# A change to a kernel

A Trainium2 kernel in raw Bass. Each change is traced through the code before it is run; then its result is given, and at the end why.

## The inputs

From the reference program:

~~~python
kernel_name = 'mk_adj_resnorm_d4_adj_r2_2b3fbe'
~~~

The reference program's inputs, by name, type and shape:

~~~text
x: float32 [2048, 128]
adj: float32 [2048, 2048]
L0_gnn_gat_W: float32 [3, 128, 128]
L0_gnn_gat_a: float32 [3, 256, 1]
L0_gnn_edge_Wih: float32 [384, 128]
L0_gnn_edge_Whh: float32 [384, 128]
L0_gnn_edge_bih: float32 [384]
L0_gnn_edge_bhh: float32 [384]
L0_gnn_node_Wih: float32 [384, 128]
L0_gnn_node_Whh: float32 [384, 128]
L0_gnn_node_bih: float32 [384]
L0_gnn_node_bhh: float32 [384]
L1_gnn_neigh_W: float32 [128, 128]
L1_gnn_lin_W: float32 [128, 256]
L2_gnn_weight: float32 [128, 128]
L2_gnn_a_l: float32 [128]
L2_gnn_a_r: float32 [128]
L2_gnn_b: float32 [128]
L3_gnn_gcn_w: float32 [128, 128]
L3_gnn_gcn_b: float32 [128]
L3_gnn_ln_g: float32 [128]
L3_gnn_ln_b: float32 [128]
L3_gnn_w_in: float32 [128, 512]
L3_gnn_conv_w: float32 [256, 4]
L3_gnn_conv_b: float32 [256]
L3_gnn_w_xp: float32 [256, 40]
L3_gnn_w_dt: float32 [8, 256]
L3_gnn_b_dt: float32 [256]
L3_gnn_A_log: float32 [256, 16]
L3_gnn_D_skip: float32 [256]
L3_gnn_w_out: float32 [256, 128]
~~~

## The kernel

This version passes the check below. Parts that the changes do not touch are left out, as marked.

~~~python
from contextlib import ExitStack
import numpy as np
import concourse.bass as bass
from concourse import mybir
ALU = mybir.AluOpType
ACT = mybir.ActivationFunctionType
AXL = mybir.AxisListType
F32 = mybir.dt.float32
BF16 = mybir.dt.bfloat16
I32 = mybir.dt.int32
P = 128
N = 2048
NT = N // P
CH = 512
NCH = N // CH
HEADS = 3
ROWS = 1 + 2 * 3 * HEADS
MASKED = 9.0e15
DI = 2
STATES = 16
DTR = 8
TAPS = 4
PAD = 4
# ... lines 24 to 30 left out
BIGW = QT0 + 4 * CH
# ... lines 32 to 38 left out
def gnn_program(nc, t, out):
    ctx = ExitStack()
    with ctx:
        ctx.enter_context(nc.allow_non_contiguous_dma(reason="small weight vectors, laid out once"))
        def sb(name, shape, dt=F32):
            return ctx.enter_context(nc.sbuf_tensor(name, shape, dt))
        def sem(name):
            return ctx.enter_context(nc.semaphore(name))
        big = sb("big", [P, BIGW])
        PS = ctx.enter_context(nc.psum_tensor("PS", [P, 8, CH], F32))
        at_dram = nc.dram_tensor("at_dram", (N, N), F32, kind="Internal").ap()
        e_dram = nc.dram_tensor("e_dram", (6, N), F32, kind="Internal").ap()
        b_dram = nc.dram_tensor("b_dram", (NCH, STATES, CH), F32, kind="Internal").ap()
        ns = sb("ns", [P, N])
        es = sb("es", [P, N])
        wt = sb("wt", [P, 15, P])
# ... lines 55 to 73 left out
        mv = sb("mv", [P, NT, 2])
        rstd = sb("rstd", [P, NT])
# ... lines 76 to 90 left out
        def region(at, words):
            return big[:, at:at + words]
        X = region(X0, N).rearrange("p (t f) -> p t f", f=P)
        XT = region(XT0, N)
        AT = region(0, NT * N).rearrange("p (t i) -> p t i", i=N)
        SC = region(SC0, 4 * N)
# ... lines 97 to 135 left out
        var_ready, std_ready, x_ready = sem("var_ready"), sem("std_ready"), sem("x_ready")
# ... lines 137 to 150 left out
        a_mm, a_ev, g_mm, g_ev, h_ready, ht_mm, ht_ev = (sem("a_mm"), sem("a_ev"), sem("g_mm"), sem("g_ev"), sem("h_ready"),
                                                         sem("ht_mm"), sem("ht_ev"))
        conv_mm, u_ready, zp_mm, zg_ready = sem("conv_mm"), sem("u_ready"), sem("zp_mm"), sem("zg_ready")
        dbc_mm, dbc_ev, piece_ev, sub_mm = sem("dbc_mm"), sem("dbc_ev"), sem("piece_ev"), sem("sub_mm")
        dt_mm, sp_abs, sp_exp, sp_ln, dt_ready, du_ready = (sem("dt_mm"), sem("sp_abs"), sem("sp_exp"), sem("sp_ln"),
                                                            sem("dt_ready"), sem("du_ready"))
        b_out, b_in = sem("b_out"), [sem("b_in0"), sem("b_in1")]
        da_ready, dbu_ready, scan_done, state_saved = sem("da_ready"), sem("dbu_ready"), sem("scan_done"), sem("state_saved")
        c_mm, cc_ready, hcd_ready, hcp_ready = sem("c_mm"), sem("cc_ready"), sem("hcd_ready"), sem("hcp_ready")
        h_var, h_log, h_root, o_var, o_log, o_root = (sem("h_var"), sem("h_log"), sem("h_root"), sem("o_var"), sem("o_log"),
                                                      sem("o_root"))
        skip_mm, y_mm, y_done, yg_ready, o_mm, o_added = (sem("skip_mm"), sem("y_mm"), sem("y_done"), sem("yg_ready"),
                                                          sem("o_mm"), sem("o_added"))
        block = ctx.enter_context(nc.Block())
        def transpose_into(bank, col, src):
            return nc.tensor.transpose(PS[:, bank, col:col + P], src, ident[:])
        H1, AHT = SC[:, 0:N], SC[:, N:2 * N]
# ... lines 168 to 172 left out
        w_out, gcn_b, ones_row = wt[:, 7:9, :], wt[0:1, 9, :], wt[0:1, 10, :]
        def strip(c, j, n=1):
            return AT[:, j:j + n, c * CH:(c + 1) * CH]
        sc_pairs = [SC[:, k * 2 * CH:(k + 1) * 2 * CH].rearrange("p (b t) -> p b t", b=DI) for k in range(8)]
        hs, hc, dbu = sc_pairs[0:3], sc_pairs[3:5], sc_pairs[5:8]
        cwb = SC[:, 14 * CH:16 * CH].rearrange("p (d k) -> p d k", k=TAPS)
        ahg, cc = XT[:, 0:CH], XT[:, CH:2 * CH]
        hcp = XT[:, 2 * CH:4 * CH].rearrange("p (b t) -> p b t", b=DI)
        u = ns[:, 0:2 * CH].rearrange("p (b t) -> p b t", b=DI)
        wconv = ns[:, 2 * CH:4 * CH].rearrange("p (k d) -> p k d", k=TAPS)
        hT = es
        bb = [strip(0, 0, 4), strip(0, 4, 4)]
        zg, dt_, du = [strip(0, 8, 2), strip(1, 0, 2)], [strip(0, 10, 2), strip(1, 2, 2)], [strip(0, 12, 2), strip(1, 4, 2)]
        pieces = [region(14 * N + CH // 2 * s, CH // 2).bitcast(BF16) for s in range(2)]
        dbc = region(15 * N, CH)
        xo = [strip(1, 6 + c)[:, 0, :].rearrange("p (s f) -> p s f", f=P) for c in range(NCH)]
        ag_tiles = ahg.rearrange("p (s f) -> p s f", f=P)
# ... lines 190 to 192 left out
        STEPS = STATES * NCH
        POOLS = (1, 4, 6)
        def on_pool(k):
            return k % 8 in POOLS and k < STEPS - 3
        def pool_before(k):
            return sum(on_pool(i) for i in range(k))
        def dve_before(k):
            return k - pool_before(k)
        xtiles = X.rearrange("p t f -> p (t f)")
        SPLIT = 1536
        def act_copy(o, i, **kw):
            return nc.scalar.activation(o, i, ACT.Copy, **kw)
        def later_loads(sp):
            sp.dma_start(dgt[:], t["L2_gnn_weight"]).then_inc(w2_in, 16)
            sp.wait_ge(gru_out, 10)
            sp.dma_start(b2b, t["L2_gnn_b"].partition_broadcast(P)).then_inc(b2_in, 16)
            sp.dma_start(gcn_w, t["L3_gnn_gcn_w"]).then_inc(w3_in, 16)
            sp.dma_start(w_in, t["L3_gnn_w_in"].rearrange("k (b m) -> k b m", m=P)).then_inc(w3_in, 16)
# ... lines 211 to 220 left out
            sp.dma_start(w_dt[96 + DTR:97 + DTR, :], t["L3_gnn_b_dt"].rearrange("(o f) -> o f", o=1)).then_inc(w4_in, 16)
            sp.wait_ge(x_ready, 12)
            sp.dma_start(cwb, t["L3_gnn_conv_w"].partition_broadcast(P)).then_inc(cw_in, 16)
            out_tiles = out.rearrange("(t p) f -> p t f", p=P)
            def store(c):
                sp.wait_ge(x_ready, 12 + c + 1 if c < NCH - 1 else 12 + NCH + 1)
                sp.dma_start(out_tiles[:, 4 * c:4 * c + 4, :], xo[c]).then_inc(out_sem, 16)
            for c in range(NCH):
                sp.wait_ge(dbc_ev, c + 1)
                sp.dma_start(b_dram[c], dbc[0:STATES, :]).then_inc(b_out, 16)
                sp.wait_ge(b_out, 16 * (c + 1))
                for r in range(4):
                    group = 4 * c + r
                    if group >= 2:
                        sp.wait_ge(dbu_ready, 4 * group - 4)
                    sp.dma_start(bb[group % 2], b_dram[c, 4 * r:4 * r + 4, :].partition_broadcast(P)).then_inc(b_in[group % 2], 16)
                    if r == 2 and c:
                        store(c - 1)
            store(NCH - 1)
            sp.wait_ge(out_sem, 64)
        def later_pool(pool):
            nc.gpsimd.memset(sel[:], 0.0).then_inc(sel_ready, 1)
            nc.gpsimd.memset(neg[:], 0.0).then_inc(neg_ready, 1)
            for p in range(3):
                pool.wait_ge(sel_ready, p + 1)
                nc.gpsimd.affine_select(out=sel[:], in_=sel[:], compare_op=ALU.not_equal, fill=1.0,
                                        base=-(32 * p + STATES), pattern=[[-1, STATES], [0, P]],
# ... lines 248 to 267 left out
            def make_du(c):
                pool.wait_ge(dt_ready, 2 * c + 2)
                pool.wait_ge(u_ready, 2 * c + 2)
                if c >= 2:
                    pool.wait_ge(dbu_ready, STATES * (c - 1))
                nc.gpsimd.tensor_tensor(du[c % 2], dt_[c % 2], u, ALU.mult).then_inc(du_ready, 1)
            def make_dbu(k):
                c, n = k // STATES, k % STATES
                group = k // 4
                if n == 0:
                    pool.wait_ge(du_ready, c + 1)
                if k % 4 == 0:
                    pool.wait_ge(b_in[group % 2], 16 * (group // 2 + 1))
                if k == 2:
                    pool.wait_ge(wconv_ready, 1)
                if k >= 3:
                    pool.wait_ge(scan_done, 2 * (k - 2))
                nc.gpsimd.tensor_tensor(dbu[k % 3], du[c % 2], bb[group % 2][:, k % 4, :].unsqueeze(1).to_broadcast([P, DI, CH]),
                                        ALU.mult).then_inc(dbu_ready, 1)
            def weigh(k):
                pool.wait_ge(scan_done, 2 * (k + 1))
                pool.wait_ge(cc_ready, pool_before(k + 1))
                if pool_before(k):
                    before = max(i for i in range(k) if on_pool(i))
                    pool.wait_ge(y_mm, before + 1)
                nc.gpsimd.tensor_tensor(hcp, cc.unsqueeze(1).to_broadcast([P, DI, CH]), hs[k % 3],
                                        ALU.mult).then_inc(hcp_ready, 1)
            make_du(0)
            for k in range(3):
# ... lines 297 to 304 left out
        def later_act(act):
# ... lines 306 to 309 left out
            def xt_copy(r, q, bank):
                act.wait_ge(xt_mm, 4 * r + q + 1)
                act_copy(XT[:, q * CH:(q + 1) * CH], PS[:, bank, :]).then_inc(xt_ev, 1)
            def evac(mm, count, dst, q, bank, done):
                act.wait_ge(mm, count)
                act_copy(dst[:, q * CH:(q + 1) * CH], PS[:, bank, :]).then_inc(done, 1)
# ... lines 316 to 380 left out
            for q in range(4):
                root(2, q)
            def a_copy(c, bank):
                act.wait_ge(a_mm, c + 1)
                if c:
                    act.wait_ge(ht_mm, c)
                act_copy(ahg, PS[:, bank, :]).then_inc(a_ev, 1)
            def relu(c, bank):
                act.wait_ge(g_mm, c + 1)
                nc.scalar.activation(ahg, PS[:, bank, :], ACT.Relu).then_inc(g_ev, 1)
            def inverse_root(ready, count, first, tiles, step, done):
                act.wait_ge(ready, count)
                cols = slice(first, first + tiles)
                nc.scalar.activation(rstd[:, cols], mv[:, cols, 1], ACT.Ln, bias=cst[:, 0:1]).then_inc(step, 1)
                act.wait_ge(step, count)
                nc.scalar.activation(rstd[:, cols], rstd[:, cols], ACT.Exp, scale=-0.5).then_inc(done, 1)
            def ht_copy(c, bank):
                act.wait_ge(ht_mm, c + 1)
                nc.scalar.activation(hT[:, c * CH:(c + 1) * CH], PS[:, bank, :], ACT.Identity, scale=ln_g[:],
                                     bias=ln_b[:]).then_inc(ht_ev, 1)
            def u_out(c, b, bank):
                act.wait_ge(conv_mm, 2 * c + b + 1)
                if c:
                    act.wait_ge(du_ready, c)
                    act.wait_ge(skip_mm, c)
                nc.scalar.activation(u[:, b, :], PS[:, bank, :], ACT.Silu, bias=conv_b[:, b:b + 1]).then_inc(u_ready, 1)
            def z_out(c, b, bank):
                act.wait_ge(zp_mm, 2 * c + b + 1)
                if c >= 2:
                    act.wait_ge(o_mm, c - 1)
                nc.scalar.activation(zg[c % 2][:, b, :], PS[:, bank, :], ACT.Silu).then_inc(zg_ready, 1)
            def dbc_copy(c, bank):
                act.wait_ge(dbc_mm, c + 1)
                act.wait_ge(ones_in_dbc, 1)
                if c:
                    act.wait_ge(b_out, 16 * c)
                    act.wait_ge(dt_mm, 2 * c)
                act_copy(dbc[0:104, :], PS[0:104, bank, :]).then_inc(dbc_ev, 1)
            def piece(c, p, bank):
                if p:
                    act.wait_ge(sub_mm, 2 * c + p)
                elif c >= 2:
                    act.wait_ge(c_mm, STATES * (c - 1))
                act_copy(pieces[c % 2][0:96, :], PS[0:96, bank, :]).then_inc(piece_ev, 1)
            def dt_abs(c, b, bank):
                act.wait_ge(dt_mm, 2 * c + b + 1)
                if c >= 2:
                    act.wait_ge(du_ready, c - 1)
                nc.scalar.activation(dt_[c % 2][:, b, :], PS[:, bank, :], ACT.Abs).then_inc(sp_abs, 1)
            def dt_log(c, b):
                act.wait_ge(sp_abs, 2 * c + b + 1)
                v = dt_[c % 2][:, b, :]
                nc.scalar.activation(v, v, ACT.Exp, scale=-1.0).then_inc(sp_exp, 1)
                act.wait_ge(sp_exp, 2 * c + b + 1)
                nc.scalar.activation(v, v, ACT.Ln, bias=1.0).then_inc(sp_ln, 1)
            def exp_and_log():
                nc.scalar.preload_act_table_set("natural_log_exp_and_others")
            def decay(j):
                k, b = j // 2, j % 2
                c, n = k // STATES, k % STATES
                if n == 0:
                    act.wait_ge(dt_ready, 2 * c + b + 1)
                if j >= 3:
                    act.wait_ge(scan_done, j - 2)
                nc.scalar.activation(PS[:, 5 + j % 3, :], dt_[c % 2][:, b, :], ACT.Exp,
                                     scale=na[:, b, n:n + 1]).then_inc(da_ready, 1)
            def c_copy(k):
                act.wait_ge(c_mm, k + 1)
                act.wait_ge(hcp_ready, pool_before(k))
                act_copy(cc, PS[:, 4, :]).then_inc(cc_ready, 1)
            def save_state(k):
                act.wait_ge(scan_done, 2 * (k + 1))
                act_copy(state[:, k % STATES, :], hs[k % 3][:, :, CH - 1]).then_inc(state_saved, 1)
            a_copy(0, 0)
            relu(0, 2)
            act.wait_ge(h_var, 1)
            nc.scalar.activation(rstd[:, 0:4], mv[:, 0:4, 1], ACT.Sqrt, bias=cst[:, 0:1]).then_inc(h_root, 1)
            act.sem_inc(h_log, 1)
            ht_copy(0, 3)
# ... lines 460 to 470 left out
                dt_log(0, b)
            piece(0, 2, 4)
            a_copy(1, 1)
            def prepare(c, n):
                if n == 0:
                    relu(c, 0)
                elif n == 1:
                    inverse_root(h_var, c + 1, 4 * c, 4, h_log, h_root)
                elif n == 2:
                    ht_copy(c, 0)
                elif n == 5:
                    u_out(c, 0, 0)
                elif n == 6:
                    u_out(c, 1, 1)
                elif n == 7:
                    for b in range(DI):
                        z_out(c, b, b)
                    exp_and_log()
                elif n == 8:
                    dbc_copy(c, 0)
                    piece(c, 0, 0)
                elif n == 9:
                    dt_abs(c, 0, 1)
                    piece(c, 1, 0)
                    dt_log(c, 0)
                elif n == 10:
                    piece(c, 2, 0)
                elif n == 11:
                    dt_abs(c, 1, 0)
                    dt_log(c, 1)
                elif n == 15 and c + 1 < NCH:
                    a_copy(c + 1, 1)
            for j in range(3):
                decay(j)
            for k in range(STEPS):
                c, n = k // STATES, k % STATES
                for j in (2 * k + 3, 2 * k + 4):
                    if j < 2 * STEPS:
                        decay(j)
                if on_pool(k):
                    c_copy(k)
                if c < NCH - 1:
                    save_state(k)
                    prepare(c + 1, n)
                if c and n == 2:
                    inverse_root(o_var, c, 4 * (c - 1), 4, o_log, o_root)
            for half in range(2):
                inverse_root(o_var, NCH + half, 4 * (NCH - 1) + 2 * half, 2, o_log, o_root)
        def later_pe(pe):
            def xt_fill(r, q, bank, src):
                for b in range(4):
                    m = transpose_into(bank, b * P, src[:, 4 * q + b, :])
                m.then_inc(xt_mm, 1)
# ... lines 524 to 559 left out
            def x_transpose(q):
                pe.wait_ge(x_ready, q + 1)
                xt_fill(1, q, 4 + q, X)
            def features(q):
                pe.wait_ge(xt_ev, 4 + q + 1)
                tiles_product(q, 4 + q, XT, wt[:, 12, :], l1_h)
# ... lines 566 to 633 left out
            def a_part(c, bank, first, last):
                for jt in range(first, last):
                    m = nc.tensor.matmul(PS[:, bank, :], X[:, jt, :], AT[:, jt, c * CH:(c + 1) * CH], start=(jt == 0),
                                         stop=(jt == NT - 1))
                if last == NT:
                    m.then_inc(a_mm, 1)
            def gcn(c, bank):
                pe.wait_ge(a_ev, c + 1)
                nc.tensor.matmul(PS[:, bank, :], ones_row, gcn_b.unsqueeze(1).to_broadcast([1, 4, P]), start=True, stop=False)
                for s in range(4):
                    m = nc.tensor.matmul(PS[:, bank, s * P:(s + 1) * P], ahg[:, s * P:(s + 1) * P], gcn_w, start=False,
                                         stop=(s == 3))
                m.then_inc(g_mm, 1)
            def h_fill(c, bank):
                pe.wait_ge(h_ready, c + 1)
                for s in range(4):
                    m = transpose_into(bank, s * P, ag_tiles[:, s, :])
                m.then_inc(ht_mm, 1)
            def conv_part(c, b, bank, shifts):
                pe.wait_ge(ht_ev, c + 1)
                for s in shifts:
                    skip = s if c == 0 else 0
                    m = nc.tensor.matmul(PS[:, bank, skip:CH], wconv[:, TAPS - 1 - s, b * P:(b + 1) * P],
                                         hT[:, c * CH + skip - s:(c + 1) * CH - s], start=(s == 0), stop=(s == TAPS - 1))
                if shifts[-1] == TAPS - 1:
                    m.then_inc(conv_mm, 1)
            def z_product(c, b, bank):
                nc.tensor.matmul(PS[:, bank, :], w_in[:, 2 + b, :], hT[:, c * CH:(c + 1) * CH], start=True,
                                 stop=True).then_inc(zp_mm, 1)
            def dbc_product(c, bank):
                pe.wait_ge(u_ready, 2 * c + 2)
                for b in range(DI):
                    m = nc.tensor.matmul(PS[0:104, bank, :], xps[:, b, :], u[:, b, :], start=(b == 0), stop=(b == 1))
                m.then_inc(dbc_mm, 1)
            def take_off(c, p, bank):
                pe.wait_ge(piece_ev, 3 * c + p + 1)
                nc.tensor.matmul(PS[0:96, bank, :], neg[64 * p:96, :], pieces[c % 2][64 * p:96, :], start=False, stop=True,
                                 skip_group_check=True).then_inc(sub_mm, 1)
            def dt_product(c, b, bank):
                pe.wait_ge(dbc_ev, c + 1)
                nc.tensor.matmul(PS[:, bank, :], w_dt[96:97 + DTR, b * P:(b + 1) * P], dbc[96:97 + DTR, :], start=True,
                                 stop=True).then_inc(dt_mm, 1)
            def out_product(c, bank, half, done):
                for s in half:
                    for b in range(DI):
                        m = nc.tensor.matmul(PS[:, bank, s * P:(s + 1) * P], zg[c % 2][:, b, s * P:(s + 1) * P], w_out[:, b, :],
                                             start=(b == 0), stop=(b == 1))
                m.then_inc(done, 1)
            def spread(k):
                c = k // STATES
                if k % STATES == 0:
                    pe.wait_ge(piece_ev, 3 * (c + 1))
                if k:
                    if on_pool(k - 1):
                        pe.wait_ge(cc_ready, pool_before(k))
                    else:
                        pe.wait_ge(hcd_ready, dve_before(k))
                nc.tensor.matmul(PS[:, 4, :], sel[:, k % STATES, :], pieces[c % 2][0:96, :], start=True,
                                 stop=True).then_inc(c_mm, 1)
            def add_up(k):
                c, n = k // STATES, k % STATES
                if n == 0:
                    if c:
                        pe.wait_ge(y_done, c)
                    for b in range(DI):
                        m = nc.tensor.matmul(PS[:, 2 + b, :], dg[:, b, :], u[:, b, :], start=True, stop=False)
                    m.then_inc(skip_mm, 1)
                if on_pool(k):
                    pe.wait_ge(hcp_ready, pool_before(k + 1))
                    v = hcp
                else:
                    pe.wait_ge(hcd_ready, dve_before(k + 1))
                    v = hc[dve_before(k) % 2]
                for b in range(DI):
                    m = nc.tensor.matmul(PS[:, 2 + b, :], ident[:], v[:, b, :], start=False, stop=(n == STATES - 1))
                m.then_inc(y_mm, 1)
            for q in range(4):
                pe.wait_ge(x_ready, 8 + q + 1)
                a_part(0, 0, 4 * q, 4 * q + 4)
            pe.wait_ge(w3_in, 16 * 9)
# ... lines 714 to 731 left out
            a_part(1, 1, 8, 9)
            take_off(0, 1, 4)
            a_part(1, 1, 9, NT)
            pe.wait_ge(sel_ready, 4)
            pe.wait_ge(zg_ready, 2)
            pe.wait_ge(dg_ready, 1)
            def prepare(c, n):
                if n == 0:
                    gcn(c, 0)
                elif n == 2:
                    h_fill(c, 0)
                elif n == 3:
                    conv_part(c, 0, 0, range(0, 2))
                elif n == 4:
                    conv_part(c, 0, 0, range(2, 4))
                elif n == 5:
                    if c >= 2:
                        pe.wait_ge(o_added, c - 1)
                    conv_part(c, 1, 1, range(0, 2))
                elif n == 6:
                    conv_part(c, 1, 1, range(2, 4))
                    pe.wait_ge(u_ready, 2 * c + 1)
                    z_product(c, 0, 0)
                elif n == 7:
                    pe.wait_ge(u_ready, 2 * c + 2)
                    z_product(c, 1, 1)
                elif n == 8:
                    pe.wait_ge(zg_ready, 2 * c + 1)
                    dbc_product(c, 0)
                elif n == 9:
                    pe.wait_ge(zg_ready, 2 * c + 2)
                    dt_product(c, 0, 1)
                    take_off(c, 0, 0)
                elif n == 10:
                    take_off(c, 1, 0)
                elif n == 11:
                    pe.wait_ge(piece_ev, 3 * (c + 1))
                    dt_product(c, 1, 0)
                if 11 <= n and c + 1 < NCH:
                    if n == 11:
                        pe.wait_ge(dt_ready, 2 * c + 1)
                    cuts = (0, 3, 6, 9, 13, 16)
                    a_part(c + 1, 1, cuts[n - 11], cuts[n - 10])
            for k in range(STEPS):
                c, n = k // STATES, k % STATES
                spread(k)
                if k:
                    add_up(k - 1)
                if c < NCH - 1:
                    prepare(c + 1, n)
                if c and n == 1:
                    pe.wait_ge(yg_ready, c)
                    if c < NCH - 1:
                        pe.wait_ge(a_ev, c + 2)
                    out_product(c - 1, 1, range(4), o_mm)
            add_up(STEPS - 1)
            for half in range(2):
                pe.wait_ge(yg_ready, NCH + half)
                out_product(NCH - 1, half, range(2 * half, 2 * half + 2), o_mm)
        def later_dve(dve, link):
            def norm(k, v, ready, residual):
                def scale(q):
                    dve.wait_ge(std_ready, 4 * k + q + 1)
# ... lines 795 to 817 left out
            def add_bank(q):
                return nc.vector.tensor_tensor(xtiles[:, q * CH:(q + 1) * CH], PS[:, 4 + q, :],
                                               xtiles[:, q * CH:(q + 1) * CH], ALU.add)
# ... lines 821 to 912 left out
            nc.vector.tensor_copy(xps[:, :, 96:104], w_xp[:, :, 0:DTR]).then_inc(xps_ready, 1)
            dve.wait_ge(a_mm, 1)
            nc.vector.memset(dbc[96:97 + DTR], 1.0).then_inc(ones_in_dbc, 1)
            def spread_of(v, first, count, done):
                for i in range(count):
                    m = nc.vector.bn_stats(stats[:, first + i, :], v[:, i, :])
                link(m)
                for i in range(count):
                    m = nc.vector.bn_aggr(mv[:, first + i, :], stats[:, first + i, :])
                m.then_inc(done, 1)
            def rescale(v, first, count, ready):
                for i in range(count):
                    m = nc.vector.tensor_scalar(v[:, i, :], v[:, i, :], mv[:, first + i, 0:1], rstd[:, first + i:first + i + 1],
                                                ALU.subtract, ALU.mult)
                m.then_inc(ready, 1)
            def h_spread(c):
                dve.wait_ge(g_ev, c + 1)
                spread_of(ag_tiles, 4 * c, 4, h_var)
            def h_rescale(c):
                dve.wait_ge(h_root, c + 1)
                rescale(ag_tiles, 4 * c, 4, h_ready)
            def softplus(c, b, bank):
                dve.wait_ge(sp_ln, 2 * c + b + 1)
                v = dt_[c % 2][:, b, :]
                nc.vector.scalar_tensor_tensor(v, PS[:, bank, :], 0.0, v, ALU.max, ALU.add).then_inc(dt_ready, 1)
            def scan(k):
                c, n = k // STATES, k % STATES
                dve.wait_ge(dbu_ready, k + 1)
                if k >= 3:
                    dve.wait_ge(state_saved, min(k - 2, STEPS - STATES))
                    if on_pool(k - 3):
                        dve.wait_ge(hcp_ready, pool_before(k - 2))
                    else:
                        dve.wait_ge(hcd_ready, dve_before(k - 2))
                if c:
                    dve.wait_ge(state_saved, k - STATES + 1)
                for b in range(DI):
                    j = 2 * k + b
                    dve.wait_ge(da_ready, j + 1)
                    nc.vector.tensor_tensor_scan(hs[k % 3][:, b, :], PS[:, 5 + j % 3, :], dbu[k % 3][:, b, :],
                                                 state[:, n, b:b + 1] if c else 0.0, ALU.mult, ALU.add).then_inc(scan_done, 1)
            def weigh(k):
                dve.wait_ge(scan_done, 2 * (k + 1))
                dve.wait_ge(c_mm, k + 1)
                own = dve_before(k)
                if own >= 2:
                    before = [i for i in range(k) if not on_pool(i)][-2]
                    dve.wait_ge(y_mm, before + 1)
                nc.vector.tensor_tensor(hc[own % 2], PS[:, 4, :].unsqueeze(1).to_broadcast([P, DI, CH]), hs[k % 3],
                                        ALU.mult).then_inc(hcd_ready, 1)
            def gated(c, cols, done):
                nc.vector.tensor_tensor(zg[c % 2][:, :, cols], PS[:, 2:4, cols], zg[c % 2][:, :, cols], ALU.mult).then_inc(done, 1)
            def residual(c, bank, first, count, done):
                tile = 4 * c + first
                link(nc.vector.tensor_tensor(xo[c][:, first:first + count, :],
                                             PS[:, bank, first * P:(first + count) * P].rearrange("p (s f) -> p s f", f=P),
                                             X[:, tile:tile + count, :], ALU.add))
            h_spread(0)
            dve.wait_ge(h_root, 1)
            link(nc.vector.reciprocal(rstd[:, 0:4], rstd[:, 0:4]))
            rescale(ag_tiles, 0, 4, h_ready)
            for b in range(DI):
                softplus(0, b, 6 + b)
            scan(0)
            for k in range(STEPS):
                c, n = k // STATES, k % STATES
                if k + 1 < STEPS:
                    scan(k + 1)
                if not on_pool(k):
                    weigh(k)
                if c < NCH - 1:
                    if n == 1:
                        h_spread(c + 1)
                    elif n == 2:
                        h_rescale(c + 1)
                    elif n == 10:
                        softplus(c + 1, 0, 1)
                    elif n == 12:
                        softplus(c + 1, 1, 0)
                if c:
                    if n == 0:
                        dve.wait_ge(y_mm, STATES * c)
                        dve.wait_ge(zg_ready, 2 * c)
                        nc.vector.tensor_tensor(zg[(c - 1) % 2], PS[:, 2:4, :], zg[(c - 1) % 2], ALU.mult).then_inc(yg_ready, 1)
                        dve.wait_ge(yg_ready, c)
                        dve.sem_inc(y_done, 1)
                    elif n == 2:
                        dve.wait_ge(o_mm, c)
                        tile = 4 * (c - 1)
                        nc.vector.tensor_tensor(xo[c - 1], PS[:, 1, :].rearrange("p (s f) -> p s f", f=P), X[:, tile:tile + 4, :],
                                                ALU.add).then_inc(o_added, 1)
                        dve.wait_ge(o_added, c)
                        spread_of(xo[c - 1], tile, 4, o_var)
                    elif n == 3:
                        dve.wait_ge(o_root, c)
                        rescale(xo[c - 1], 4 * (c - 1), 4, x_ready)
            last = NCH - 1
            dve.wait_ge(y_mm, STEPS)
            for half in range(2):
                gated(last, slice(half * CH // 2, (half + 1) * CH // 2), yg_ready)
            for half in range(2):
                dve.wait_ge(o_mm, last + half + 1)
                residual(last, half, 2 * half, 2, o_added)
                spread_of(xo[last][:, 2 * half:2 * half + 2, :], 4 * last + 2 * half, 2, o_var)
            for half in range(2):
                dve.wait_ge(o_root, last + half + 1)
                rescale(xo[last][:, 2 * half:2 * half + 2, :], 4 * last + 2 * half, 2, x_ready)
        @block.sync
        def _(sp):
            sp.dma_start(X, x_tiles).then_inc(x_in, 16)
# ... lines 1023 to 1063 left out
        def _(pool):
            nc.gpsimd.memset(ident[:], 0.0).then_inc(ident_ready, 1)
            nc.gpsimd.memset(cst[:, 0:1], 1e-5).then_inc(ident_ready, 1)
            nc.gpsimd.memset(cst[:, 1:2], 1.0).then_inc(ident_ready, 1)
            nc.gpsimd.memset(smask[:, 0], 0.0).then_inc(ident_ready, 1)
            nc.gpsimd.memset(smask[:, 1], 1.0).then_inc(ident_ready, 1)
            pool.wait_ge(ident_ready, 5)
            nc.gpsimd.affine_select(out=ident[:], in_=ident[:], compare_op=ALU.not_equal, fill=1.0, base=0,
                                    pattern=[[-1, P]], channel_multiplier=1).then_inc(ident_ready, 1)
            nc.gpsimd.memset(comb[0:ROWS], 0.0).then_inc(comb_ready, 1)
            for p in range(3):
                pool.wait_ge(comb_ready, p + 1)
                nc.gpsimd.affine_select(out=comb[0:ROWS], in_=comb[0:ROWS], compare_op=ALU.not_equal, fill=-1.0,
                                        base=-(1 + 3 * p), pattern=[[-9, 2], [-1, 3]],
                                        channel_multiplier=1).then_inc(comb_ready, 1)
            later_pool(pool)
# ... lines 1080 to 1291 left out
            def link(ins):
                count[0] += 1
                ins.then_inc(dch, 1)
                dve.wait_ge(dch, count[0])
# ... lines 1296 to 1446 left out
_INS = ["x", "adj", "L0_gnn_gat_W", "L0_gnn_gat_a", "L0_gnn_edge_Wih", "L0_gnn_edge_Whh", "L0_gnn_edge_bih",
# ... lines 1448 to 1451 left out
def kernel(**inputs):
# ... lines 1453 to 1458 left out
    for name in _INS:
        a = _np.ascontiguousarray(inputs[name])
        arrays[f"in_{name}"] = a
        aps[name] = nc.dram_tensor(f"in_{name}", a.shape, _mybir.dt.from_np(a.dtype), kind="ExternalInput").ap()
    out = nc.dram_tensor("out_x", (N, P), F32, kind="ExternalOutput").ap()
# ... lines 1464 to 1467 left out
~~~

## The check

Each version is built for the chip and then run in the instruction-level simulator with its race detector on. The run must end, and the outputs must be finite and agree with the reference within bounds. A version can fail by a data race, a semaphore race, a deadlock, NaN or inf, wrong values, a read of memory that it has not written, or a refusal by the build. The simulator fills memory that was never written with NaN and refuses most reads of bytes that still belong to an earlier tile.

## Change 1, to the kernel above

~~~diff
--- before.py
+++ after.py
@@ -48,7 +48,7 @@
         PS = ctx.enter_context(nc.psum_tensor("PS", [P, 8, CH], F32))
         at_dram = nc.dram_tensor("at_dram", (N, N), F32, kind="Internal").ap()
         e_dram = nc.dram_tensor("e_dram", (6, N), F32, kind="Internal").ap()
-        b_dram = nc.dram_tensor("b_dram", (NCH, STATES, CH), F32, kind="Internal").ap()
+        b_dram = nc.dram_tensor("b_dram", (NCH, 2 * STATES, CH), F32, kind="Internal").ap()
         ns = sb("ns", [P, N])
         es = sb("es", [P, N])
         wt = sb("wt", [P, 15, P])
@@ -155,8 +155,9 @@
         dt_mm, sp_abs, sp_exp, sp_ln, dt_ready, du_ready = (sem("dt_mm"), sem("sp_abs"), sem("sp_exp"), sem("sp_ln"),
                                                             sem("dt_ready"), sem("du_ready"))
         b_out, b_in = sem("b_out"), [sem("b_in0"), sem("b_in1")]
+        c_in = [sem("c_in%d" % r) for r in range(4)]
         da_ready, dbu_ready, scan_done, state_saved = sem("da_ready"), sem("dbu_ready"), sem("scan_done"), sem("state_saved")
-        c_mm, cc_ready, hcd_ready, hcp_ready = sem("c_mm"), sem("cc_ready"), sem("hcd_ready"), sem("hcp_ready")
+        c_mm, hcd_ready, hcp_ready = sem("c_mm"), sem("hcd_ready"), sem("hcp_ready")
         h_var, h_log, h_root, o_var, o_log, o_root = (sem("h_var"), sem("h_log"), sem("h_root"), sem("o_var"), sem("o_log"),
                                                       sem("o_root"))
         skip_mm, y_mm, y_done, yg_ready, o_mm, o_added = (sem("skip_mm"), sem("y_mm"), sem("y_done"), sem("yg_ready"),
@@ -176,8 +177,9 @@
         sc_pairs = [SC[:, k * 2 * CH:(k + 1) * 2 * CH].rearrange("p (b t) -> p b t", b=DI) for k in range(8)]
         hs, hc, dbu = sc_pairs[0:3], sc_pairs[3:5], sc_pairs[5:8]
         cwb = SC[:, 14 * CH:16 * CH].rearrange("p (d k) -> p d k", k=TAPS)
-        ahg, cc = XT[:, 0:CH], XT[:, CH:2 * CH]
-        hcp = XT[:, 2 * CH:4 * CH].rearrange("p (b t) -> p b t", b=DI)
+        ahg = XT[:, 0:CH]
+        hcp = [XT[:, 2 * CH:4 * CH].rearrange("p (b t) -> p b t", b=DI), strip(1, 14, 2)]
+        cc = [strip(1, 10 + r)[:, 0, :] for r in range(4)]
         u = ns[:, 0:2 * CH].rearrange("p (b t) -> p b t", b=DI)
         wconv = ns[:, 2 * CH:4 * CH].rearrange("p (k d) -> p k d", k=TAPS)
         hT = es
@@ -198,6 +200,11 @@
             return sum(on_pool(i) for i in range(k))
         def dve_before(k):
             return k - pool_before(k)
+        def sums_at(k):
+            return [i for i in (k - 2, k - 1) if 0 <= i < STEPS and on_pool(i) == (i == k - 2)]
+        sum_order = [i for k in range(STEPS + 2) for i in sums_at(k)]
+        def sums_with(k):
+            return sum_order.index(k) + 1
         xtiles = X.rearrange("p t f -> p (t f)")
         SPLIT = 1536
         def act_copy(o, i, **kw):
@@ -227,13 +234,21 @@
                 sp.dma_start(out_tiles[:, 4 * c:4 * c + 4, :], xo[c]).then_inc(out_sem, 16)
             for c in range(NCH):
                 sp.wait_ge(dbc_ev, c + 1)
-                sp.dma_start(b_dram[c], dbc[0:STATES, :]).then_inc(b_out, 16)
+                sp.dma_start(b_dram[c], dbc[0:2 * STATES, :]).then_inc(b_out, 16)
                 sp.wait_ge(b_out, 16 * (c + 1))
+                if c == 0:
+                    sp.wait_ge(a_mm, 2)
                 for r in range(4):
                     group = 4 * c + r
                     if group >= 2:
                         sp.wait_ge(dbu_ready, 4 * group - 4)
                     sp.dma_start(bb[group % 2], b_dram[c, 4 * r:4 * r + 4, :].partition_broadcast(P)).then_inc(b_in[group % 2], 16)
+                    for k in range(4 * group, 4 * group + 4):
+                        if on_pool(k):
+                            p, row = pool_before(k), STATES + k % STATES
+                            if p >= 4:
+                                sp.wait_ge(hcp_ready, p - 3)
+                            sp.dma_start(cc[p % 4], b_dram[c, row].partition_broadcast(P)).then_inc(c_in[p % 4], 16)
                     if r == 2 and c:
                         store(c - 1)
             store(NCH - 1)
@@ -285,12 +300,13 @@
                 nc.gpsimd.tensor_tensor(dbu[k % 3], du[c % 2], bb[group % 2][:, k % 4, :].unsqueeze(1).to_broadcast([P, DI, CH]),
                                         ALU.mult).then_inc(dbu_ready, 1)
             def weigh(k):
+                p = pool_before(k)
                 pool.wait_ge(scan_done, 2 * (k + 1))
-                pool.wait_ge(cc_ready, pool_before(k + 1))
-                if pool_before(k):
-                    before = max(i for i in range(k) if on_pool(i))
-                    pool.wait_ge(y_mm, before + 1)
-                nc.gpsimd.tensor_tensor(hcp, cc.unsqueeze(1).to_broadcast([P, DI, CH]), hs[k % 3],
+                pool.wait_ge(c_in[p % 4], 16 * (p // 4 + 1))
+                if p >= 2:
+                    earlier = [i for i in range(k) if on_pool(i)][p - 2]
+                    pool.wait_ge(y_mm, sums_with(earlier))
+                nc.gpsimd.tensor_tensor(hcp[p % 2], cc[p % 4].unsqueeze(1).to_broadcast([P, DI, CH]), hs[k % 3],
                                         ALU.mult).then_inc(hcp_ready, 1)
             make_du(0)
             for k in range(3):
@@ -387,7 +403,7 @@
                 act_copy(ahg, PS[:, bank, :]).then_inc(a_ev, 1)
             def relu(c, bank):
                 act.wait_ge(g_mm, c + 1)
-                nc.scalar.activation(ahg, PS[:, bank, :], ACT.Relu).then_inc(g_ev, 1)
+                nc.scalar.activation(PS[:, bank, :], PS[:, bank, :], ACT.Relu).then_inc(g_ev, 1)
             def inverse_root(ready, count, first, tiles, step, done):
                 act.wait_ge(ready, count)
                 cols = slice(first, first + tiles)
@@ -444,10 +460,6 @@
                     act.wait_ge(scan_done, j - 2)
                 nc.scalar.activation(PS[:, 5 + j % 3, :], dt_[c % 2][:, b, :], ACT.Exp,
                                      scale=na[:, b, n:n + 1]).then_inc(da_ready, 1)
-            def c_copy(k):
-                act.wait_ge(c_mm, k + 1)
-                act.wait_ge(hcp_ready, pool_before(k))
-                act_copy(cc, PS[:, 4, :]).then_inc(cc_ready, 1)
             def save_state(k):
                 act.wait_ge(scan_done, 2 * (k + 1))
                 act_copy(state[:, k % STATES, :], hs[k % 3][:, :, CH - 1]).then_inc(state_saved, 1)
@@ -471,48 +483,45 @@
                 dt_log(0, b)
             piece(0, 2, 4)
             a_copy(1, 1)
-            def prepare(c, n):
+            for j in range(3):
+                decay(j)
+            relu(1, 1)
+            def next_chunk(c, n):
                 if n == 0:
-                    relu(c, 0)
-                elif n == 1:
                     inverse_root(h_var, c + 1, 4 * c, 4, h_log, h_root)
                 elif n == 2:
-                    ht_copy(c, 0)
-                elif n == 5:
-                    u_out(c, 0, 0)
-                elif n == 6:
-                    u_out(c, 1, 1)
+                    ht_copy(c, 1)
+                elif n == 4 or n == 6:
+                    u_out(c, n // 2 - 2, 0)
+                    exp_and_log()
                 elif n == 7:
-                    for b in range(DI):
-                        z_out(c, b, b)
-                    exp_and_log()
-                elif n == 8:
                     dbc_copy(c, 0)
                     piece(c, 0, 0)
-                elif n == 9:
-                    dt_abs(c, 0, 1)
-                    piece(c, 1, 0)
-                    dt_log(c, 0)
-                elif n == 10:
-                    piece(c, 2, 0)
-                elif n == 11:
-                    dt_abs(c, 1, 0)
-                    dt_log(c, 1)
-                elif n == 15 and c + 1 < NCH:
-                    a_copy(c + 1, 1)
-            for j in range(3):
-                decay(j)
+                elif n == 8 or n == 9:
+                    piece(c, n - 7, 0)
+                elif n == 10 or n == 12:
+                    dt_abs(c, n // 2 - 5, 0)
+                    dt_log(c, n // 2 - 5)
+                elif n >= 14:
+                    z_out(c, n - 14, 0)
+                    exp_and_log()
+            def chunk_after(c, n):
+                if n == 14:
+                    a_copy(c, 1)
+                elif n == 15:
+                    relu(c, 1)
             for k in range(STEPS):
                 c, n = k // STATES, k % STATES
                 for j in (2 * k + 3, 2 * k + 4):
                     if j < 2 * STEPS:
                         decay(j)
-                if on_pool(k):
-                    c_copy(k)
                 if c < NCH - 1:
                     save_state(k)
-                    prepare(c + 1, n)
-                if c and n == 2:
+                if c < NCH - 2:
+                    chunk_after(c + 2, n)
+                if c < NCH - 1:
+                    next_chunk(c + 1, n)
+                if c and n == 4:
                     inverse_root(o_var, c, 4 * (c - 1), 4, o_log, o_root)
             for half in range(2):
                 inverse_root(o_var, NCH + half, 4 * (NCH - 1) + 2 * half, 2, o_log, o_root)
@@ -680,14 +689,11 @@
                                              start=(b == 0), stop=(b == 1))
                 m.then_inc(done, 1)
             def spread(k):
-                c = k // STATES
+                c, d = k // STATES, dve_before(k)
                 if k % STATES == 0:
                     pe.wait_ge(piece_ev, 3 * (c + 1))
-                if k:
-                    if on_pool(k - 1):
-                        pe.wait_ge(cc_ready, pool_before(k))
-                    else:
-                        pe.wait_ge(hcd_ready, dve_before(k))
+                if d:
+                    pe.wait_ge(hcd_ready, d)
                 nc.tensor.matmul(PS[:, 4, :], sel[:, k % STATES, :], pieces[c % 2][0:96, :], start=True,
                                  stop=True).then_inc(c_mm, 1)
             def add_up(k):
@@ -700,7 +706,7 @@
                     m.then_inc(skip_mm, 1)
                 if on_pool(k):
                     pe.wait_ge(hcp_ready, pool_before(k + 1))
-                    v = hcp
+                    v = hcp[pool_before(k) % 2]
                 else:
                     pe.wait_ge(hcd_ready, dve_before(k + 1))
                     v = hc[dve_before(k) % 2]
@@ -732,58 +738,64 @@
             a_part(1, 1, 8, 9)
             take_off(0, 1, 4)
             a_part(1, 1, 9, NT)
+            gcn(1, 1)
             pe.wait_ge(sel_ready, 4)
             pe.wait_ge(zg_ready, 2)
             pe.wait_ge(dg_ready, 1)
-            def prepare(c, n):
-                if n == 0:
-                    gcn(c, 0)
+            def next_chunk(c, n):
+                if n == 1:
+                    h_fill(c, 1)
                 elif n == 2:
-                    h_fill(c, 0)
+                    pe.wait_ge(zg_ready, 2 * c)
+                    conv_part(c, 0, 0, range(0, 1))
                 elif n == 3:
-                    conv_part(c, 0, 0, range(0, 2))
+                    conv_part(c, 0, 0, range(1, 4))
                 elif n == 4:
-                    conv_part(c, 0, 0, range(2, 4))
+                    pe.wait_ge(u_ready, 2 * c + 1)
+                    conv_part(c, 1, 0, range(0, 2))
                 elif n == 5:
-                    if c >= 2:
-                        pe.wait_ge(o_added, c - 1)
-                    conv_part(c, 1, 1, range(0, 2))
+                    conv_part(c, 1, 0, range(2, 4))
                 elif n == 6:
-                    conv_part(c, 1, 1, range(2, 4))
-                    pe.wait_ge(u_ready, 2 * c + 1)
+                    dbc_product(c, 0)
+                elif n == 7 or n == 8:
+                    take_off(c, n - 7, 0)
+                elif n == 9:
+                    pe.wait_ge(piece_ev, 3 * (c + 1))
+                    dt_product(c, 0, 0)
+                elif n == 11:
+                    pe.wait_ge(dt_ready, 2 * c + 1)
+                    dt_product(c, 1, 0)
+                elif n == 13:
+                    pe.wait_ge(dt_ready, 2 * c + 2)
                     z_product(c, 0, 0)
-                elif n == 7:
-                    pe.wait_ge(u_ready, 2 * c + 2)
-                    z_product(c, 1, 1)
-                elif n == 8:
+                elif n == 14:
                     pe.wait_ge(zg_ready, 2 * c + 1)
-                    dbc_product(c, 0)
-                elif n == 9:
-                    pe.wait_ge(zg_ready, 2 * c + 2)
-                    dt_product(c, 0, 1)
-                    take_off(c, 0, 0)
-                elif n == 10:
-                    take_off(c, 1, 0)
-                elif n == 11:
-                    pe.wait_ge(piece_ev, 3 * (c + 1))
-                    dt_product(c, 1, 0)
-                if 11 <= n and c + 1 < NCH:
-                    if n == 11:
-                        pe.wait_ge(dt_ready, 2 * c + 1)
-                    cuts = (0, 3, 6, 9, 13, 16)
-                    a_part(c + 1, 1, cuts[n - 11], cuts[n - 10])
+                    z_product(c, 1, 0)
+            cuts = {4: (0, 1), 7: (1, 3), 8: (3, 5), 9: (5, 7), 10: (7, 9), 11: (9, 11), 12: (11, 14), 13: (14, 16)}
+            def chunk_after(c, n):
+                if n == 4:
+                    if c >= 3:
+                        pe.wait_ge(o_added, c - 2)
+                    pe.wait_ge(ht_ev, c)
+                if n in cuts:
+                    a_part(c, 1, *cuts[n])
+                elif n == 14:
+                    gcn(c, 1)
             for k in range(STEPS):
                 c, n = k // STATES, k % STATES
-                spread(k)
-                if k:
-                    add_up(k - 1)
-                if c < NCH - 1:
-                    prepare(c + 1, n)
-                if c and n == 1:
+                if not on_pool(k):
+                    spread(k)
+                for i in sums_at(k):
+                    add_up(i)
+                if c and n == 2:
                     pe.wait_ge(yg_ready, c)
                     if c < NCH - 1:
-                        pe.wait_ge(a_ev, c + 2)
+                        pe.wait_ge(ht_ev, c + 2)
                     out_product(c - 1, 1, range(4), o_mm)
+                if c < NCH - 1:
+                    next_chunk(c + 1, n)
+                if c < NCH - 2:
+                    chunk_after(c + 2, n)
             add_up(STEPS - 1)
             for half in range(2):
                 pe.wait_ge(yg_ready, NCH + half)
@@ -920,17 +932,19 @@
                 for i in range(count):
                     m = nc.vector.bn_aggr(mv[:, first + i, :], stats[:, first + i, :])
                 m.then_inc(done, 1)
-            def rescale(v, first, count, ready):
+            def rescale(v, src, first, count, ready):
                 for i in range(count):
-                    m = nc.vector.tensor_scalar(v[:, i, :], v[:, i, :], mv[:, first + i, 0:1], rstd[:, first + i:first + i + 1],
+                    m = nc.vector.tensor_scalar(v[:, i, :], src[:, i, :], mv[:, first + i, 0:1], rstd[:, first + i:first + i + 1],
                                                 ALU.subtract, ALU.mult)
                 m.then_inc(ready, 1)
-            def h_spread(c):
+            def bank_tiles(bank):
+                return PS[:, bank, :].rearrange("p (s f) -> p s f", f=P)
+            def h_spread(c, bank):
                 dve.wait_ge(g_ev, c + 1)
-                spread_of(ag_tiles, 4 * c, 4, h_var)
-            def h_rescale(c):
+                spread_of(bank_tiles(bank), 4 * c, 4, h_var)
+            def h_rescale(c, bank):
                 dve.wait_ge(h_root, c + 1)
-                rescale(ag_tiles, 4 * c, 4, h_ready)
+                rescale(ag_tiles, bank_tiles(bank), 4 * c, 4, h_ready)
             def softplus(c, b, bank):
                 dve.wait_ge(sp_ln, 2 * c + b + 1)
                 v = dt_[c % 2][:, b, :]
@@ -956,8 +970,8 @@
                 dve.wait_ge(c_mm, k + 1)
                 own = dve_before(k)
                 if own >= 2:
-                    before = [i for i in range(k) if not on_pool(i)][-2]
-                    dve.wait_ge(y_mm, before + 1)
+                    earlier = [i for i in range(k) if not on_pool(i)][-2]
+                    dve.wait_ge(y_mm, sums_with(earlier))
                 nc.vector.tensor_tensor(hc[own % 2], PS[:, 4, :].unsqueeze(1).to_broadcast([P, DI, CH]), hs[k % 3],
                                         ALU.mult).then_inc(hcd_ready, 1)
             def gated(c, cols, done):
@@ -967,45 +981,42 @@
                 link(nc.vector.tensor_tensor(xo[c][:, first:first + count, :],
                                              PS[:, bank, first * P:(first + count) * P].rearrange("p (s f) -> p s f", f=P),
                                              X[:, tile:tile + count, :], ALU.add))
-            h_spread(0)
+            h_spread(0, 2)
             dve.wait_ge(h_root, 1)
             link(nc.vector.reciprocal(rstd[:, 0:4], rstd[:, 0:4]))
-            rescale(ag_tiles, 0, 4, h_ready)
+            h_rescale(0, 2)
             for b in range(DI):
                 softplus(0, b, 6 + b)
             scan(0)
+            h_spread(1, 1)
             for k in range(STEPS):
                 c, n = k // STATES, k % STATES
                 if k + 1 < STEPS:
                     scan(k + 1)
                 if not on_pool(k):
                     weigh(k)
+                if c and n == 0:
+                    dve.wait_ge(y_mm, STATES * c)
+                    dve.wait_ge(zg_ready, 2 * c)
+                    nc.vector.tensor_tensor(zg[(c - 1) % 2], PS[:, 2:4, :], zg[(c - 1) % 2], ALU.mult).then_inc(yg_ready, 1)
+                    dve.wait_ge(yg_ready, c)
+                    dve.sem_inc(y_done, 1)
+                if c and n == 3:
+                    dve.wait_ge(o_mm, c)
+                    tile = 4 * (c - 1)
+                    nc.vector.tensor_tensor(xo[c - 1], bank_tiles(1), X[:, tile:tile + 4, :], ALU.add).then_inc(o_added, 1)
+                    dve.wait_ge(o_added, c)
+                    spread_of(xo[c - 1], tile, 4, o_var)
+                if c and n == 4:
+                    dve.wait_ge(o_root, c)
+                    rescale(xo[c - 1], xo[c - 1], 4 * (c - 1), 4, x_ready)
                 if c < NCH - 1:
-                    if n == 1:
-                        h_spread(c + 1)
-                    elif n == 2:
-                        h_rescale(c + 1)
-                    elif n == 10:
-                        softplus(c + 1, 0, 1)
-                    elif n == 12:
-                        softplus(c + 1, 1, 0)
-                if c:
                     if n == 0:
-                        dve.wait_ge(y_mm, STATES * c)
-                        dve.wait_ge(zg_ready, 2 * c)
-                        nc.vector.tensor_tensor(zg[(c - 1) % 2], PS[:, 2:4, :], zg[(c - 1) % 2], ALU.mult).then_inc(yg_ready, 1)
-                        dve.wait_ge(yg_ready, c)
-                        dve.sem_inc(y_done, 1)
-                    elif n == 2:
-                        dve.wait_ge(o_mm, c)
-                        tile = 4 * (c - 1)
-                        nc.vector.tensor_tensor(xo[c - 1], PS[:, 1, :].rearrange("p (s f) -> p s f", f=P), X[:, tile:tile + 4, :],
-                                                ALU.add).then_inc(o_added, 1)
-                        dve.wait_ge(o_added, c)
-                        spread_of(xo[c - 1], tile, 4, o_var)
-                    elif n == 3:
-                        dve.wait_ge(o_root, c)
-                        rescale(xo[c - 1], 4 * (c - 1), 4, x_ready)
+                        h_rescale(c + 1, 1)
+                    elif n == 10 or n == 12:
+                        softplus(c + 1, n // 2 - 5, 0)
+                if c < NCH - 2 and n == 15:
+                    h_spread(c + 2, 1)
             last = NCH - 1
             dve.wait_ge(y_mm, STEPS)
             for half in range(2):
@@ -1016,7 +1027,8 @@
                 spread_of(xo[last][:, 2 * half:2 * half + 2, :], 4 * last + 2 * half, 2, o_var)
             for half in range(2):
                 dve.wait_ge(o_root, last + half + 1)
-                rescale(xo[last][:, 2 * half:2 * half + 2, :], 4 * last + 2 * half, 2, x_ready)
+                part = xo[last][:, 2 * half:2 * half + 2, :]
+                rescale(part, part, 4 * last + 2 * half, 2, x_ready)
         @block.sync
         def _(sp):
             sp.dma_start(X, x_tiles).then_inc(x_in, 16)
~~~

### Trace

1. The hunks, in order.
- `b_dram` grows to 2*STATES rows per chunk.
- Semaphores `c_in[0..3]` are added and `cc_ready` is removed.
- `cc` becomes four strips, `strip(1, 10..13)`. `hcp` becomes two buffers, XT columns 2*CH..4*CH and `strip(1, 14, 2)`.
- `sums_at`, `sum_order` and `sums_with` define a new order for `add_up`.
- SP stores 32 rows of `dbc`, waits `a_mm` 2 once, and loads C rows into `cc[p % 4]`.
- Pool `weigh` waits `c_in` and `y_mm` by `sums_with`.
- `relu` writes in place in PSUM.
- ACT drops `c_copy`. `prepare` is replaced by `next_chunk` and `chunk_after`, with bank 0 and bank 1 roles moved.
- PE `spread` loses its `cc_ready` wait and waits `hcd_ready` d. It is called only for steps not on Pool. `add_up` picks `hcp[...]`.
- PE's `next_chunk` and `chunk_after` reschedule bank 0 and bank 1, and `gcn(1, 1)` moves ahead of the loop.
- DVE `rescale` takes a source, the statistics read PSUM, `weigh` uses `sums_with`, and the loop is reordered.

2. C rows through DRAM. Do rows 16..31 of `dbc` hold C? `sel` is filled with `base=-(32 * p + STATES)`, so step n picks row 16+n of each 32-row piece, and C is at rows 16..31. The load uses `row = STATES + k % STATES`, the same row. `b_out` reaches 16*(c+1) before the load, so the data has landed. `dbc_copy` of the next chunk still waits `b_out` 16*c. Closed.

3. New storage. `strip(1, 10..15)` lies in AT rows 10..15, columns 512..1023. `xo` ends at `strip(1, 9)`, `du[1]` is rows 4..5, `pieces` and `dbc` sit in columns 0..511 of rows 14 and 15. The last printed reader of the old contents is `a_part(1, 1, 9, NT)`, which increments `a_mm` to 2, and SP has `sp.wait_ge(a_mm, 2)` before any `cc` load. `hcp[1]` is first written by Pool for p=1 after `c_in[1]` >= 16, which follows that wait. Lines 168 to 172 and 190 to 192 are left out and may name other strips, so no more is claimed for them.

4. Does the SP wait on `a_mm` 2 block the start? PE reaches the end of `a_part(1, 1, ...)` after `take_off(0, 1, 4)`, which waits `piece_ev` from ACT; neither depends on `bb`. `a_copy(1, 1)` waits `a_mm` 2 and `ht_mm` 1, then `gcn(1, 1)` waits `a_ev` 2, then `relu(1, 1)` waits `g_mm` 2. ACT runs decays 0, 1, 2 before it, needing `dt_ready` 1 and 2 from the DVE softplus calls, which precede `scan(0)`. No cycle there.

5. PSUM statistics. `relu(0, 2)` writes bank 2 in fp32, legal for ScalarE. `h_spread(0, 2)` follows `g_ev` 1. The rescale writes `ahg` after `g_ev`, itself after `g_mm`, so `gcn` has finished reading `ahg`. For chunk 1, bank 1 is read by DVE after `g_ev` 2, and `h_fill(1, 1)` overwrites it only after `h_ready` 2, incremented by the last rescale instruction. Each VectorE instruction has one PSUM tensor input. PE lines 714 to 731 are left out; the printed lines show no conflict.

6. Order of sums. At k=1 `sums_at` gives [0]; at k=2 it gives [] because step 1 is on Pool and step 0 is not k-2 on Pool; at k=3 it gives [1, 2]. At k=6 it gives [4, 5] and at k=8 it gives [6, 7]. At the end, `sums_at(63)` gives [62], and `add_up(63)` follows. Every step appears once, so `sums_with` counts match `y_mm`.

7. Bank 4 and `c_mm`. The increment is in `spread`: `nc.tensor.matmul(PS[:, 4, :], ...).then_inc(c_mm, 1)`. The call is now guarded by `if not on_pool(k)`. With `POOLS = (1, 4, 6)`, the steps that spread are 0, 2, 3, 5, 7, 8, and so on, and `c_mm` after `spread(k)` equals `dve_before(k) + 1`. Does the reader count the same way? DVE `weigh` keeps `dve.wait_ge(c_mm, k + 1)` as a context line. Its neighbours were changed, this line was not.

8. By hand on the three queues.
- k=0: `spread(0)` has d=0, so no `hcd_ready` wait; `c_mm` becomes 1. DVE `weigh(0)` waits `c_mm` 1, passes, and `hcd_ready` becomes 1.
- k=1: PE skips the spread, runs `add_up(0)` and `h_fill(1, 1)`. DVE runs `scan(2)`, no weigh. Pool `weigh(1)` needs `scan_done` 4 and `c_in[0]` 16, both reachable.
- k=2: `spread(2)` has d=1, waits `hcd_ready` 1, and `c_mm` becomes 2. DVE runs `scan(3)` first, then `weigh(2)` waits `c_mm` >= 3.
- k=3: `spread(3)` would be the third increment, but has d = `dve_before(3)` = 2 and waits `hcd_ready` >= 2. That second increment is `weigh(2)` itself.

9. Could anything else raise `c_mm`? No hunk adds an increment; `piece` only waits on it, and the removed `c_copy` only waited. In the passing code one increment per k made k+1 exact, so an extra one elsewhere would have let the wait pass early. Could DVE stall sooner, in `scan(3)`? It waits `hcd_ready` 1, `dbu_ready` 4, `state_saved` 1 and `da_ready` 7 and 8. `decay(7)` at ACT k=2 waits `scan_done` 5 and `decay(8)` waits `scan_done` 6, both from `scan(2)`. ACT's other work before that point, `save_state(0..2)` and `inverse_root(h_var, 2, ...)`, is fed: `h_var` 2 comes from `h_spread(1, 1)`. The printed waits allow it. Even if it stalled there, the result would be the same kind.

10. The other side of the cycle: PE is in order and stands at `pe.wait_ge(hcd_ready, 2)`; DVE stands at `c_mm` >= 3. Neither wait can be met on any schedule.

11. Remaining places. `piece` for c>=2 waits `c_mm` 16*(c-1), also on the old count, and it would be short by the Pool steps; it lies past the stall. Before k=3, conv of chunk 1 writes bank 0 after `zg_ready` 2 and `ht_ev` 2, with no printed rival. Nothing found there precedes the stall.

12. Weighing: storage, DRAM rows and PSUM statistics close on the printed lines. The `c_mm` count cannot be met at step 2 on any schedule: a cycle between `spread(3)` on PE and `weigh(2)` on DVE. The forecast is a deadlock.

Verdict before the run: it deadlocks (chance of passing: 2 in 100).

### Result

The version deadlocked.

~~~text
DeadlockException: Deadlock detected!
simulate(): machine quiescent with 46 timeline(s) still parked — deadlock:
  core 0 I-1559: parked on SemWait { wait: SyncWait { sync_type: semaphore, id: 233, ant_name: Some("scan_done"), wait_mode: sem_ge_imm, wait_value: Some(9), wait_reg: None }, receive_overhead_ns: 8 }
  core 0 I-174: parked on SemWait { wait: SyncWait { sync_type: semaphore, id: 232, ant_name: Some("dbu_ready"), wait_mode: sem_ge_imm, wait_value: Some(8), wait_reg: None }, receive_overhead_ns: 0 }
  core 0 I-371: parked on SemWait { wait: SyncWait { sync_type: semaphore, id: 233, ant_name: Some("scan_done"), wait_mode: sem_ge_imm, wait_value: Some(10), wait_reg: None }, receive_overhead_ns: 8 }
  core 0 I-3793: parked on SemWait { wait: SyncWait { sync_type: semaphore, id: 236, ant_name: Some("hcd_ready"), wait_mode: sem_ge_imm, wait_value: Some(2), wait_reg: None }, receive_overhead_ns: 29 }
[cut]
~~~

## Trying a fix

Steps 7, 8 and 10 found it: the printed wait for `hcd_ready` 2 is PE's in `spread(3)`, while DVE's `c_mm` wait is likely in the cut part. Both `c_mm` waits, in `weigh` and `piece`, need counts of DVE steps; extra spreads would restore dropped work.

~~~diff
--- before.py
+++ after.py
@@ -437,5 +437,5 @@
                     act.wait_ge(sub_mm, 2 * c + p)
                 elif c >= 2:
-                    act.wait_ge(c_mm, STATES * (c - 1))
+                    act.wait_ge(c_mm, dve_before(STATES * (c - 1)))
                 act_copy(pieces[c % 2][0:96, :], PS[0:96, bank, :]).then_inc(piece_ev, 1)
             def dt_abs(c, b, bank):
@@ -968,5 +968,5 @@
             def weigh(k):
                 dve.wait_ge(scan_done, 2 * (k + 1))
-                dve.wait_ge(c_mm, k + 1)
+                dve.wait_ge(c_mm, dve_before(k) + 1)
                 own = dve_before(k)
                 if own >= 2:
~~~

`weigh(2)` now waits `c_mm` 2, which `spread(2)` supplies before PE reaches `spread(3)`. `piece(2, 0)` and `piece(3, 0)` wait 10 and 20, the exact numbers of spreads that read the buffer's earlier chunks. Later increments come from the same queue, so the counts stay sound. The printed bank handovers trace through all chunks; the remaining risk is the left-out lines naming storage that the new strips use. Chance of passing: 88 in 100.

The patched version passed the check.

The pass confirms that the two patched counts cure the deadlock together; neither hunk was tested alone, and the patched version was not run on a chip. No wait is added, and every part of the change stays. The forecast's "the exact numbers of spreads that read the buffer's earlier chunks" holds for 10 but not for 20: that total also counts chunk 0's ten spreads, which read the other buffer. No further place shows.

## Why change 1 failed

The deciding rule, from the code, is that a wait may count only increments that can come without it. Before the change every step ran `spread`, so `k + 1` and `STATES * (c - 1)` were exact. A chip would very likely hang too (not run): the Trainium skill's page on debugging hangs lists an unsatisfiable set of semaphore waits as a cause.

The trace in hindsight. The trace's forecast was right, and steps 7, 8 and 10 decided it.

Step 9 is false in "ACT's other work before that point, `save_state(0..2)`". `decay(7)` and `decay(8)` are issued at k=2 before `save_state(2)`, so only `save_state(0)` and `save_state(1)` come first. The conclusion stands.

The result bears on step 9's doubt: waits for `scan_done` 9 and 10 fit `scan(3)` complete at 8. Step 11's second count, in `piece`, is corrected in the patched version. Steps 3 and 5 left unseen lines open; the passing run found no fault there.

To carry over. When a semaphore's increment is made conditional on the step, recount every wait on that semaphore on each engine, including waits in unchanged lines, and follow the first step after a skipped increment.
